# A change to a kernel

A Trainium2 kernel in raw Bass. Each change is traced through the code before it is run; then its result is given, and at the end why.

## The inputs

The reference program's inputs, by name, type and shape:

~~~text
x: float32 [1354, 256]
adj: float32 [1354, 1354]
L0_gnn_Wq: float32 [256, 256]
L0_gnn_bq: float32 [256]
L0_gnn_Wk: float32 [256, 256]
L0_gnn_bk: float32 [256]
L0_gnn_Wv: float32 [256, 256]
L0_gnn_bv: float32 [256]
L1_gnn_W_sa: float32 [256, 256]
L1_gnn_a_sa: float32 [1, 512]
L1_gnn_W_gcnb: float32 [256, 256]
L1_gnn_b_gcnb: float32 [256]
L1_gnn_Wa: float32 [1, 512]
L1_gnn_ba: float32 [1]
L1_gnn_Wb: float32 [1, 512]
L1_gnn_bb: float32 [1]
L2_gnn_W: float32 [256, 256]
L2_gnn_b: float32 [256]
L3_gnn_W: float32 [256, 256]
L3_gnn_U: float32 [256, 256]
~~~

## The kernel

This version passes the check below. Parts that the changes do not touch are left out, as marked.

~~~python
from contextlib import ExitStack
import concourse.bass as bass
from concourse import mybir
ALU = mybir.AluOpType
ACT = mybir.ActivationFunctionType
F32 = mybir.dt.float32
F32R = mybir.dt.float32r
AX_X = mybir.AxisListType.X
P = 128
N = 1354
D = 256
C = D // P
NB = -(-N // P)
# ... lines 14 to 16 left out
WA = D + 4
BANK = 512
SCORE_CHUNKS = [(0, 452), (452, 452), (904, N - 904)]
PAIRS = (NB + 1) // 2
XB = 3
PER_BANK = 4
P_CHUNKS = [(b * BANK, min((b + 1) * BANK, N)) for b in range(XB)]
# ... lines 24 to 29 stand in the diff
HALF_SCALE = 0.5 * D ** -0.5
def graph_layers_kernel(nc, x, adj, adjT, wq, wk, wvT, wsa, wgcn, w2, w3, w3T, u3T, asa, cols, rows, eye, out):
    with ExitStack() as ctx:
        def sb(name, shape, dt=F32):
            return ctx.enter_context(nc.sbuf_tensor(name, shape, dt))
        def ps(name, shape):
            return ctx.enter_context(nc.psum_tensor(name, shape, F32))
        def sem(name):
            return ctx.enter_context(nc.semaphore(name))
# ... lines 39 to 46 left out
        v_hi = sb("v_hi", [P, NB, W], F32R)
        v_lo = sb("v_lo", [P, NB, W], F32R)
        wa_hi = sb("wa_hi", [P, C, WA], F32R)
# ... lines 50 to 63 stand in the diff
        wlr = sb("wlr", [P, C, 2])
        bqk = sb("bqk", [P, C])
        bqc = sb("bqc", [P, 1])
        bq_rep = sb("bq_rep", [P, C, P])
        ident = sb("ident", [P, P])
# ... lines 69 to 82 left out
        vb_buf = sb("vb_buf", [P, 2, D])
        stats = sb("stats", [P, 6])
        mv = sb("mv", [P, 2])
        veps = sb("veps", [P, 1])
# ... lines 87 to 93 stand in the diff
        r_all = sb("r_all", [P, NB])
        mx3 = sb("mx3", [P, 4])
        mx = sb("mx", [P, 1])
# ... lines 97 to 111 left out
        slb = a_buf[0]
        s_pair = [s_buf, a_buf[1]]
        def h_block(i, layer):
# ... lines 115 to 122 stand in the diff
                      for h in (h_hi, h_lo)]
        wq_sb, wk_sb, w3T_sb, u3T_sb, gq, uw = [
            adjT_sb[:, n // 2, (n % 2) * C * D:(n % 2 + 1) * C * D].rearrange("p (c n) -> p c n", c=C)
            for n in range(6)]
        bv_row, b2_row, bg_row, bab = rows_sb[:, 0:D], rows_sb[:, D:2 * D], rows_sb[:, 2 * D:3 * D], rows_sb[:, 3 * D:]
        bq_col, bk_col = cols_sb[:, 0, :], cols_sb[:, 1, :]
        ps_s = ps("ps_s", [P, 3, BANK])
        ps_x = ps("ps_x", [P, XB, BANK])
        ps_o = ps("ps_o", [P, BANK])
        ps_t = ps("ps_t", [P, BANK])
        ps_pair = [ps_o, ps_t]
# ... lines 134 to 140 stand in the diff
        adj_in = [sem("adj_in0"), sem("adj_in1")]
        out_sent = sem("out_sent")
        passed = sem("passed")
        consts_set, pads_set, ident_in = sem("consts_set"), sem("pads_set"), sem("ident_in")
        prep_mm, prep_cp, prep_v = sem("prep_mm"), sem("prep_cp"), sem("prep_v")
        cols_in, wv_in, uw_set, gram_set = sem("cols_in"), sem("wv_in"), sem("uw_set"), sem("gram_set")
        w_hi_set, w_lo_set = sem("w_hi_set"), sem("w_lo_set")
        stats_done, mv_done, veps_set, ln_done = sem("stats_done"), sem("mv_done"), sem("veps_set"), sem("ln_done")
        z_done, zt_done, hhi_done, hlo_done = sem("z_done"), sem("zt_done"), sem("hhi_done"), sem("hlo_done")
        proj_done, biased = sem("proj_done"), sem("biased")
        vhi_done, vlo_done = sem("vhi_done"), sem("vlo_done")
        t_done, thi_done, tlo_done = sem("t_done"), sem("thi_done"), sem("tlo_done")
        scored, added, maxed, shifted, nb_done = (sem("scored"), sem("added"), sem("maxed"), sem("shifted"),
                                                  sem("nb_done"))
        exp_done, p_done, p_end_done, pt_done = sem("exp_done"), sem("p_done"), sem("p_end_done"), sem("pt_done")
        phi_done, plo_done, agg_done = sem("phi_done"), sem("plo_done"), sem("agg_done")
# ... lines 157 to 162 stand in the diff
                                                         sem("exp1_done"))
        nonzero_done, deg_mm = sem("nonzero_done"), sem("deg_mm")
        phi1_done, plo1_done, ahi_done, alo_done = sem("phi1_done"), sem("plo1_done"), sem("ahi_done"), sem("alo_done")
        xa_done, xb_done, t1_done = sem("xa_done"), sem("xb_done"), sem("t1_done")
        zz_done, t2_done, ez_done = sem("zz_done"), sem("t2_done"), sem("ez_done")
        al_set, ral_done, sal_done, z1_done, th_done, half_done, counted = (
            sem(n) for n in ("al_set", "ral_done", "sal_done", "z1_done", "th_done", "half_done", "counted"))
        x1_added, deg_done, mask2_done, agg2_done, x2_added = (sem("x1_added"), sem("deg_done"), sem("mask2_done"),
                                                               sem("agg2_done"), sem("x2_added"))
        from_one = [agg_done, proj_done, x1_added, agg2_done, ln_done, mv_done, th_done, vlo_done, x_added, hlo_done,
# ... lines 173 to 177 left out
        def wait(eng, s, value):
            if not (isinstance(value, int) and value <= 0):
                eng.wait_ge(s, value + 1 if any(s is t for t in from_one) else value)
# ... lines 181 to 190 left out
        def _(sp):
            def weight(dst, src, signal):
                sp.dma_start(dst, src.rearrange("(c p) n -> p c n", p=P)).then_inc(signal, 16)
            def x_part(part):
                b0, b1 = X_PARTS[part]
                sp.dma_start(x_sb[:, b0:b1, :],
                             x[b0 * P:b1 * P, :].rearrange("(b p) d -> p b d", p=P)).then_inc(x_in[part], 16)
            sp.dma_start(cols_sb[:, :, :], cols).then_inc(cols_in, 16)
# ... lines 199 to 203 left out
            sp.dma_start(ident[:, :], eye).then_inc(ident_in, 16)
            x_part(2)
            sp.wait_ge(pads_set, 1)
            sp.dma_start(x_sb[0:LAST, NB - 1, :], x[(NB - 1) * P:N, :]).then_inc(x_in[-1], 16)
            weight(w3T_sb[:, :, :], w3T, lw_in)
            weight(u3T_sb[:, :, :], u3T, lw_in)
            sp.dma_start(rows_sb[:, :], rows.partition_broadcast(P)).then_inc(v_in, 16)
            sp.dma_start(asa_sb[:, :, :], asa.partition_broadcast(P)).then_inc(v_in, 16)
            def adj_rows(i, u, half, a):
                base = 6 * a if u == 0 else 5 * a
                if a == 0:
                    if not isinstance(i, int) or i >= 2:
                        wait_apart(sp, added, 3 * i - 3)
                        wait_apart(sp, nonzero_done, i - 1)
                elif not isinstance(i, int) or i >= 2:
                    wait(sp, p_done, (XB - 1) * (i - 1))
                    wait_apart(sp, p_end_done, i - 1)
                sp.dma_start(a_buf[u][:, 0:N], adj[bass.ds(i * P, P), :]).then_inc(adj_in[u], 16)
            def adj_last(a):
                if a == 0:
                    wait(sp, added, 3 * (NB - 2))
                    wait(sp, nonzero_done, NB - 2)
                else:
                    wait(sp, p_done, (XB - 1) * (NB - 2))
                    wait(sp, p_end_done, NB - 2)
                sp.dma_start(a_buf[0][0:LAST, 0:N], adj[(NB - 1) * P:N, :]).then_inc(adj_in[0], 16)
            adj_rows(0, 0, 0, 0)
            adj_rows(1, 1, 0, 0)
            weight(wsa_sb[:, :, 0:D], wsa, v_in)
            weight(wg_sb[:, :, 0:D], wgcn, v_in)
            with sp.Fori(1, (NB - 1) // 2, 1) as k:
                for u in range(2):
                    adj_rows(2 * k + u, u, k, 0)
            adj_last(0)
            sp.wait_ge(prep_mm, 5)
            sp.wait_ge(w_lo_set, 2)
# ... lines 240 to 246 stand in the diff
            adj_rows(1, 1, 0, 1)
            with sp.Fori(1, (NB - 1) // 2, 1) as k:
                for u in range(2):
                    adj_rows(2 * k + u, u, k, 1)
            adj_last(1)
            def send(i):
                wait(sp, x_added, NB + i + 1)
                sp.dma_start(out[bass.ds(i * P, P), :], x_sb[:, i, :]).then_inc(out_sent, 16)
            with sp.Fori(0, NB - 1, 1) as i:
                send(i)
            wait(sp, x_added, 2 * NB)
            sp.dma_start(out[(NB - 1) * P:N, :], x_sb[0:LAST, NB - 1, :]).then_inc(out_sent, 16)
            sp.wait_ge(out_sent, 16 * NB)
        @block.gpsimd
        def _(pool):
# ... lines 262 to 266 left out
            def ln(i, base):
                wait_apart(pool, mv_done, base + i + 1)
                pool.tensor_scalar(veps[:, :], mv[:, 1:2], EPS, None, ALU.add).then_inc(veps_set, 1)
                pool.tensor_scalar(negmean[:, :], mv[:, 0:1], -1.0, None, ALU.mult)
# ... lines 271 to 273 left out
                pool.tensor_tensor(mr_all[:, i, 0:1], negmean[:, :], mr_all[:, i, 1:2], ALU.mult).then_inc(ln_done, 1)
            start_counts(pool, ln_done, x1_added)
            for part, (b0, b1) in enumerate(X_PARTS):
                b1 = NB if part == len(X_PARTS) - 1 else b1
                wait(pool, mv_done, b1)
                pool.tensor_scalar(mr_all[:, b0:b1, 1], mr_all[:, b0:b1, 1], EPS, None, ALU.add)
                pool.tensor_scalar(mr_all[:, b0:b1, 0], mr_all[:, b0:b1, 0], -1.0, None,
                                   ALU.mult).then_inc(veps_set, 1)
                pool.wait_ge(veps_set, part + 1)
                pool.tensor_tensor(mr_all[:, b0:b1, 1], mr_all[:, b0:b1, 1], mhalf[:, 0:1].broadcast_to((P, b1 - b0)),
                                   ALU.pow).then_inc(rstd_set, 1)
                pool.wait_ge(rstd_set, part + 1)
                pool.tensor_tensor(mr_all[:, b0:b1, 0], mr_all[:, b0:b1, 0], mr_all[:, b0:b1, 1],
                                   ALU.mult).then_inc(ln_done, b1 - b0)
            def count(i, rows):
                wait(pool, counted, i + 1)
                wait(pool, nonzero_done, i + 1)
                pool.tensor_tensor(cnt[0:rows, 0:N], f(cnt[0:rows, 0:N]), f(m_tmp[0:rows, 0:N]),
                                   ALU.add).then_inc(counted, 1)
# ... lines 293 to 296 left out
            pool.tensor_tensor(x_sb[:, :, :], x_sb[:, :, :], bv_row.unsqueeze(1).broadcast_to((P, NB, D)),
                               ALU.add).then_inc(bv_added, 1)
# ... lines 299 to 304 left out
                ln(i, NB)
            def sums(i, u, j0=0, j1=NB):
                if not isinstance(i, int) or i >= 2:
# ... lines 308 to 314 stand in the diff
                pool.tensor_tensor(at_lo[:, :], adjT_sb[:, i, :], f(at_hi[:, :]), ALU.subtract).then_inc(alo_done, 1)
            def add_half(i):
# ... lines 317 to 322 stand in the diff
            sums(0, 0, EARLY, NB).then_inc(sums_done, 1)
            sums(1, 1).then_inc(sums_done, 1)
            adj_lo(1)
            sums(2, 0).then_inc(sums_done, 1)
            def step1(i, u):
                inside = not isinstance(i, int)
                if inside or i + 3 < NB:
                    sums(i + 3, 1 - u).then_inc(sums_done, 1)
                if inside or i + 2 < NB:
                    adj_lo(i + 2)
# ... lines 333 to 338 stand in the diff
                step1(2 * k + 2, 0)
            for i in range(NB - 4, NB):
                step1(i, i % 2)
# ... lines 342 to 344 left out
            def plus_eye(i, u, half_i):
                wait(pool, adj_in[u], 16 * (half_i + 1 + (6 if u == 0 else 5)))
                pool.tensor_tensor(a_buf[u][:, bass.ds(i * P, P)], a_buf[u][:, bass.ds(i * P, P)], ident[:, :],
                                   ALU.add).then_inc(eye_added, 1)
            def times_s(i, u):
                for b, (at, end) in enumerate(P_CHUNKS[:-1]):
                    wait(pool, exp_done, XB * (NB + i) + b + 1)
                    pool.tensor_tensor(p_buf[:, at:end], p_buf[:, at:end], a_buf[u][:, at:end],
                                       ALU.mult).then_inc(p_done, 1)
# ... lines 354 to 361 left out
            pool.tensor_tensor(a_buf[0][:, (NB - 1) * P:N], a_buf[0][:, (NB - 1) * P:N], ident[:, 0:LAST],
                               ALU.add).then_inc(eye_added, 1)
# ... lines 364 to 366 left out
        def _(act):
            start_counts(act, th_done, t1_done)
            def split_w(dst, src):
                act.activation(dst, src, ACT.Copy).then_inc(w_hi_set, 1)
            def h_hi_part(i, layer):
# ... lines 372 to 374 left out
                act.activation(h_block(i, layer)[0], ps_x[:, i % 2, 0:D].rearrange("p (c n) -> p c n", c=C),
                               ACT.Relu).then_inc(hhi_done, 1)
            def z(i, layer):
                wait(act, ln_done, layer * NB + i + 1)
                if i >= 2:
                    wait(act, zt_done, layer * NB + i - 1)
# ... lines 381 to 394 stand in the diff
                h_hi_part(0, layer)
                z(2, layer)
                h_hi_part(1, layer)
                z(3, layer)
            def project_all(layer, others={}):
                for i in range(NB + 1):
                    if i in others:
                        others[i]()
                    if i + 2 < NB:
                        h_hi_part(i + 2, layer)
                    if i >= 1:
                        values(i - 1, layer)
                    if i + 4 < NB:
                        z(i + 4, layer)
            def t_hi_part(pair, n, a):
                wait(act, t_done, a * PAIRS + pair + 1)
                for c in range(C):
                    src = ps_t[:, c * D:c * D + n]
                    if a == 0:
                        ins = act.activation(t_hi[:, c, 0:n], src, ACT.Identity, bias=bqk[:, c:c + 1])
                    else:
                        ins = act.activation(t_hi[:, c, 0:n], src, ACT.Copy)
                ins.then_inc(thi_done, 1)
            def exp(i, u, a):
                wait(act, nb_done, a * NB + i + 1)
                wait(act, pt_done, XB * (a * NB + i))
                for b, (at, end) in enumerate(P_CHUNKS):
                    act.activation(p_buf[:, at:end], s_buf[:, at:end], ACT.Exp, bias=nb[:, 0:1],
                                   scale=1.0 if a else 2.0, accum_out=rowsum3[:, u, b:b + 1]).then_inc(exp_done, 1)
            def p_hi_part(i, a):
                for b in range(XB):
                    n = min(PER_BANK, NB - PER_BANK * b) * P
# ... lines 427 to 430 left out
                    act.activation(pt_hi[:, b * BANK:b * BANK + n], ps_x[:, b, 0:n], ACT.Copy).then_inc(phi_done, 1)
# ... lines 432 to 457 left out
            split_w(wb_hi[:, :, :], wv_sb[:, :, :])
            z(3, 0)
            def split_gq():
                act.wait_ge(prep_cp, 4)
                split_w(wa_hi[:, :, 0:D], gq)
            project_all(0, {2: split_gq, T_STEP + 1: lambda: t_hi_part(0, 2 * P, 0)})
            act.wait_ge(prep_mm, 4)
            act.activation(uw, ps_o[:, :].rearrange("p (c n) -> p c n", c=C), ACT.Copy).then_inc(uw_set, 1)
            def weights1():
                act.wait_ge(prep_v, 6)
                wait(act, proj_done, NB)
# ... lines 469 to 475 stand in the diff
                act.wait_ge(prep_mm, 5)
                act.activation(gram[:, :, :], ps_o[:, :].rearrange("p (c n) -> p c n", c=C),
                               ACT.Copy).then_inc(gram_set, 1)
            attention(0, set_gram, weights1)
            def adj_hi(i):
                wait(act, ahi_used, i)
                wait(act, alo_done, i)
                act.activation(at_hi[:, :], adjT_sb[:, i, :], ACT.Copy).then_inc(ahi_done, 1)
# ... lines 484 to 491 stand in the diff
                wait(act, plo1_done, i)
                act.activation(pt_hi[:, :], s_pair[u][:, :], ACT.Exp, scale=-1.0 / TINY).then_inc(phi1_done, 1)
                act.activation(p_buf[:, :], s_pair[u][:, :], ACT.Exp, scale=-1.0 / TINY).then_inc(exp1_done, 1)
            def gate_exp(i):
                wait(act, zz_done, 2 * i + 2)
                wait(act, al_set, 2 * i)
                act.activation(ez[:, :], zzb[:, :], ACT.Exp, scale=-1.0).then_inc(ez_done, 1)
            def t1(i, u):
                wait(act, sal_done, i + 1)
                wait(act, z1_done, i)
                act.activation(t1_buf[:, :], ps_xa[u][:, 0:D], ACT.Copy, scale=sal[:, 0:1]).then_inc(t1_done, 1)
            def tanh(i, u):
                wait(act, z1_done, i + 1)
                wait(act, x1_added, i)
                act.activation(th_buf[:, :], t2_buf[:, u, :], ACT.Tanh, scale=0.5).then_inc(th_done, 1)
                wait(act, th_done, i + 1)
# ... lines 508 to 513 stand in the diff
                gate_exp(i)
                if inside or i + 1 < NB:
                    exp1(i + 1, 1 - u)
                t1(i, u)
# ... lines 518 to 529 left out
            split_w(wa_hi[:, :, 0:D], w2_sb[:, :, :])
            first_h(2)
            gate_exp(NB - 1)
            project_all(2, {1: lambda: t1(NB - 1, 0), 2: lambda: tanh(NB - 1, 0)})
# ... lines 534 to 536 left out
            split_w(wa_hi[:, :, 0:D], gram[:, :, :])
            split_w(wb_hi[:, :, 0:D], w3_sb[:, :, :])
# ... lines 539 to 541 left out
            project_all(3, {T_STEP + 1: lambda: t_hi_part(0, 2 * P, 1)})
            attention(1)
        @block.vector
        def _(dve):
            def split_w(dst, src, hi, n):
                dve.wait_ge(w_hi_set, n)
                dve.tensor_tensor(dst, src, f(hi), ALU.subtract).then_inc(w_lo_set, 1)
# ... lines 549 to 554 left out
            def h_lo_part(i, layer):
                wait(dve, hhi_done, layer * NB + i + 1)
                hi, lo = h_block(i, layer)
                dve.scalar_tensor_tensor(out=lo, in0=ps_x[:, i % 2, 0:D].rearrange("p (c n) -> p c n", c=C),
                                         scalar=0.0, in1=f(hi), op0=ALU.max, op1=ALU.subtract).then_inc(hlo_done, 1)
            def bias(i):
# ... lines 561 to 576 stand in the diff
                    wait(dve, vhi_done, (4 * NB if layer else 0) + i + 1)
                    if layer == 0:
                        dve.tensor_scalar(r_all[:, i:i + 1], bank[:, D:D + 1], bqc[:, 0:1], None, ALU.add)
                    dve.tensor_tensor(v_lo[:, i, 0:D], bank[:, 0:D], f(v_hi[:, i, 0:D]),
                                      ALU.subtract).then_inc(vlo_done, 1)
                else:
                    wait(dve, vhi_done, 3 * NB + i + 1)
                    dve.tensor_tensor(v_lo[:, i, 0:D], vb_buf[:, u, :], f(v_hi[:, i, 0:D]),
                                      ALU.subtract).then_inc(vlo_done, 1)
# ... lines 586 to 588 left out
            def project_all(layer, others={}):
                for i in range(NB + 1):
                    if i in others:
                        others[i]()
                    if i + 2 < NB:
                        h_lo_part(i + 2, layer)
                    if i < NB and layer == 2:
                        bias(i)
                    if i >= 1:
                        v_lo_part(i - 1, layer)
            def t_lo_part(pair, n, a):
                wait(dve, thi_done, a * PAIRS + pair + 1)
                for c in range(C):
                    src = ps_t[:, c * D:c * D + n]
                    if a == 0:
                        ins = dve.scalar_tensor_tensor(out=t_lo[:, c, 0:n], in0=src, scalar=bqk[:, c:c + 1],
                                                       in1=f(t_hi[:, c, 0:n]), op0=ALU.add, op1=ALU.subtract)
                    else:
                        ins = dve.tensor_tensor(t_lo[:, c, 0:n], src, f(t_hi[:, c, 0:n]), ALU.subtract)
                ins.then_inc(tlo_done, 1)
            def mask_rows(i, u, half_i, a):
# ... lines 610 to 614 left out
                else:
                    wait(dve, eye_added, i + 1)
                    dve.tensor_scalar(m_buf[u][:, 0:N], a_buf[u][:, 0:N], 0.0, -BIG, ALU.is_le,
                                      ALU.mult).then_inc(mask3_done, 1)
            def add_adj(i, u, half_i, a):
# ... lines 620 to 625 left out
                for n, (at, size) in enumerate(SCORE_CHUNKS):
                    wait_apart(dve, scored, 3 * (a * NB + i) + n + 1)
                    dve.tensor_tensor_reduce(s_buf[:, at:at + size], ps_s[:, n, 0:size],
                                             extra[:, at:at + size] if a == 0 else f(extra[:, at:at + size]),
                                             1.0, -3.4e38, ALU.add, ALU.max, mx3[:, n:n + 1]).then_inc(added, 1)
# ... lines 631 to 633 left out
                if a == 0:
                    r = r_all[:, bass.ds(i, 1)]
                    dve.tensor_scalar(mr[:, :], mx[:, :], r, None, ALU.add).then_inc(shifted, 1)
                    wait(dve, shifted, i + 1)
                    dve.tensor_scalar(nb[:, :], mr[:, :], r, -2.0, ALU.subtract, ALU.mult).then_inc(nb_done, 1)
                else:
                    dve.tensor_scalar(nb[:, :], mx[:, :], -1.0, None, ALU.mult).then_inc(nb_done, 1)
            def times_s(i, u, a):
                if a:
# ... lines 643 to 645 left out
                    dve.tensor_tensor(p_buf[:, at:end], p_buf[:, at:end], a_buf[u][:, at:end],
                                      ALU.mult).then_inc(p_end_done, 1)
            def p_lo_part(i, a):
                for b in range(XB):
                    n = min(PER_BANK, NB - PER_BANK * b) * P
                    wait(dve, phi_done, XB * (a * NB + i) + b + 1)
                    dve.tensor_tensor(pt_lo[:, b * BANK:b * BANK + n], ps_x[:, b, 0:n],
                                      f(pt_hi[:, b * BANK:b * BANK + n]), ALU.subtract).then_inc(plo_done, 1)
            def add_out(i, u, a):
                wait(dve, exp_done, XB * (a * NB + i) + XB)
                wait(dve, rinv_done, a * NB + i)
                dve.tensor_reduce(rowsum[:, :], rowsum3[:, u, :], AX_X, ALU.add).then_inc(summed, 1)
# ... lines 658 to 662 left out
                dve.scalar_tensor_tensor(out=x_sb[:, i, :], in0=ps_o[:, 0:D], scalar=rinv[:, 0:1], in1=x_sb[:, i, :],
                                         op0=ALU.mult, op1=ALU.add).then_inc(x_added, 1)
# ... lines 665 to 711 left out
            dve.memset(halves[:, :], 0.5)
            dve.wait_ge(cols_in, 16)
            for c in range(C):
# ... lines 715 to 723 stand in the diff
                final = part == len(X_PARTS) - 1
                b1 = NB if final else b1
                dve.wait_ge(x_in[part], 32 if final else 16)
# ... lines 727 to 733 left out
            dve.tensor_scalar(wv_sb[:, :, D:D + 1], ps_x[:, 2, 0:C].unsqueeze(2), HALF_SCALE, None,
                              ALU.mult).then_inc(prep_cp, 1)
            first_h(0)
            dve.wait_ge(prep_mm, 2)
            dve.tensor_scalar(bqk[:, :], ps_x[:, 2, C:2 * C], HALF_SCALE, None, ALU.mult).then_inc(prep_cp, 1)
            dve.tensor_scalar(bqc[:, :], ps_x[:, 2, 2 * C:2 * C + 1], HALF_SCALE, None, ALU.mult).then_inc(prep_cp, 1)
            x_part_stats(1)
            split_w(wb_lo[:, :, :], wv_sb[:, :, :], wb_hi[:, :, :], 1)
            x_part_stats(2)
            def set_gq():
                dve.wait_ge(prep_mm, 3)
                dve.tensor_scalar(gq, ps_o[:, :].rearrange("p (c n) -> p c n", c=C), HALF_SCALE, None,
                                  ALU.mult).then_inc(prep_cp, 1)
            project_all(0, {1: set_gq, 4: lambda: split_w(wa_lo[:, :, 0:D], gq, wa_hi[:, :, 0:D], 2),
                            T_STEP + 1: lambda: t_lo_part(0, 2 * P, 0)})
            def weights1():
                dve.wait_ge(v_in, 64)
                for c in range(C):
# ... lines 752 to 767 stand in the diff
                if j1 < NB:
                    dve.wait_ge(early_sums, 1)
                else:
                    wait(dve, sums_done, i + 1)
                return dve.scalar_tensor_tensor(out=s_pair[u][:, at], in0=adjT_sb[:, i, at], scalar=0.0,
                                                in1=s_pair[u][:, at], op0=ALU.is_equal, op1=ALU.add)
# ... lines 774 to 776 left out
            project_all(1, {NB: masked_early})
            def leaky(i, u):
                wait(dve, masked_done, i + 1)
                dve.scalar_tensor_tensor(out=s_pair[u][:, :], in0=s_pair[u][:, :], scalar=0.01, in1=s_pair[u][:, :],
                                         op0=ALU.mult, op1=ALU.max).then_inc(leaky_done, 1)
# ... lines 782 to 785 left out
            def gates_in(i, u):
# ... lines 787 to 789 left out
                dve.tensor_tensor(zz[:, :], ps_xb[u][:, D:W], ext_all[:, i, :], ALU.add).then_inc(zz_done, 1)
                dve.tensor_tensor(t2_buf[:, u, :], ps_xb[u][:, 0:D], bg_row, ALU.add).then_inc(t2_done, 1)
                wait(dve, zz_done, 2 * i + 1)
                dve.tensor_scalar(zzb[:, :], zz[:, :], -87.0, None, ALU.max).then_inc(zz_done, 1)
            def gate(i, u):
# ... lines 795 to 797 left out
                dve.tensor_scalar(al[:, 0:2], ez[:, :], 1.0, None, ALU.add).then_inc(al_set, 1)
                dve.tensor_scalar(al[:, 2:3], ps_xa[u][:, D:D + 1], EPS, None, ALU.add).then_inc(al_set, 1)
# ... lines 800 to 804 left out
                dve.tensor_tensor(sal[:, :], ral[:, 0:1], ral[:, 2:3], ALU.mult).then_inc(sal_done, 1)
            def join(i, u):
                wait(dve, t1_done, i + 1)
                wait(dve, t2_done, i + 1)
                dve.scalar_tensor_tensor(out=t2_buf[:, u, :], in0=t2_buf[:, u, :], scalar=ral[:, 1:2], in1=t1_buf[:, :],
                                         op0=ALU.mult, op1=ALU.add).then_inc(z1_done, 1)
            def stats1(i):
                wait_apart(dve, x1_added, i + 1)
                ln_stats(i, 2 * NB)
# ... lines 814 to 819 left out
            def step1(i, u):
# ... lines 821 to 826 left out
                if inside or i >= 1:
                    stats1(i - 1)
                if inside or i + 1 < NB:
                    p1_lo(i + 1)
                join(i, u)
            step1(0, 0)
            with dve.Fori(0, (NB - 3) // 2, 1) as k:
# ... lines 834 to 852 stand in the diff
                dve.tensor_scalar(m_buf[u][:, :], adjT_sb[:, i, :], 0.0, None, ALU.not_equal).then_inc(mask2_done, 1)
            def out2(i, u):
                wait(dve, agg2_done, i + 1)
                dve.scalar_tensor_tensor(out=x_sb[:, i, :], in0=ps_pair[u][:, 0:D], scalar=rdeg[:, bass.ds(i, 1)],
                                         in1=x_sb[:, i, :], op0=ALU.mult, op1=ALU.add).then_inc(x2_added, 1)
                wait_apart(dve, x2_added, i + 1)
                ln_stats(i, 3 * NB)
            dve.wait_ge(deg_done, 2)
# ... lines 861 to 868 stand in the diff
                    out2(2 * k + u, u)
            mask2(NB - 1, 0)
            out2(NB - 3, 0)
# ... lines 872 to 874 left out
            project_all(3, {T_STEP + 1: lambda: t_lo_part(0, 2 * P, 1)})
            attention(1)
        @block.tensor
        def _(pe):
            start_counts(pe, agg_done, proj_done, agg2_done, hi_used, hi1_used, ahi_used)
            def weight_product(out_ap, lhsT, rhs):
                for m in range(C):
                    for c in range(C):
                        ins = pe.matmul(out_ap[:, m * D:(m + 1) * D], lhsT[:, c, m * P:(m + 1) * P], rhs[:, c, :],
                                        start=(c == 0), stop=(c == C - 1))
                ins.then_inc(prep_mm, 1)
            def transpose_z(i, layer):
# ... lines 887 to 890 left out
                for c in range(C):
                    ins = pe.transpose(ps_x[:, u, c * P:(c + 1) * P], z_buf[:, u, c * P:(c + 1) * P], ident[:, :])
                ins.then_inc(zt_done, 1)
            def weight_column(col, w, b):
                for m in range(C):
                    for c in range(C):
                        ins = pe.matmul(ps_x[:, 2, col + m:col + m + 1], w[:, c, m * P:(m + 1) * P], b[:, c:c + 1],
                                        start=(c == 0), stop=(c == C - 1))
                return ins
            pe.wait_ge(w_in, 32)
            pe.wait_ge(prep_v, 1)
# ... lines 902 to 907 left out
            for c in range(C):
                ins = pe.matmul(ps_x[:, 2, 2 * C:2 * C + 1], bq_rep[:, c, :], bk_col[:, c:c + 1],
                                start=(c == 0), stop=(c == C - 1))
# ... lines 911 to 923 stand in the diff
                    return ins
                if layer == 0:
# ... lines 926 to 940 stand in the diff
                else:
                    ins = product(bank[:, 0:D], h, [(w[0][:, 0:D], w[1][:, 0:D]) for w in wb])
                ins.then_inc(proj_done, 1)
            def project_all(layer, weights, others={}):
                pe.wait_ge(w_lo_set, weights)
                for i in range(NB):
                    if i + 2 < NB:
                        transpose_z(i + 2, layer)
                    project(i, layer)
                    if i in others:
                        others[i]()
            def make_t(pair, at, n, a):
                wait(pe, tlo_done, a * PAIRS + pair)
                for m in range(C):
                    for c in range(C):
                        ins = products(pe, ps_t[:, m * D:m * D + n],
                                       (wa_hi[:, c, m * P:(m + 1) * P], wa_lo[:, c, m * P:(m + 1) * P]),
                                       (hT[0][:, c, bass.ds(at, n)], hT[1][:, c, bass.ds(at, n)]), c == 0, c == C - 1)
                ins.then_inc(t_done, 1)
            def score(i, u, pair, a, first=False):
                wait(pe, tlo_done, a * PAIRS + pair + 1)
                mine = slice(u * P, (u + 1) * P)
                for n, (at, size) in enumerate(SCORE_CHUNKS):
                    if first and n == 1:
                        wait(pe, vlo_done, 5 * NB if a else NB)
                    wait(pe, added, 3 * (a * NB + i - 1) + n + 1)
                    for c in range(C):
                        ins = products(pe, ps_s[:, n, 0:size], (t_hi[:, c, mine], t_lo[:, c, mine]),
                                       (hT[0][:, c, at:at + size], hT[1][:, c, at:at + size]), c == 0, c == C - 1)
                    ins.then_inc(scored, 1)
            def transpose_p(i, a):
                for b in range(XB):
# ... lines 973 to 979 left out
                    n = min(PER_BANK, NB - PER_BANK * b)
                    for t in range(n):
                        j = PER_BANK * b + t
                        ins = pe.transpose(ps_x[:, b, t * P:(t + 1) * P], p_buf[:, j * P:(j + 1) * P], ident[:, :])
                    ins.then_inc(pt_done, 1)
            def weighted(out_ap, p, v, wait_lo, hi_sem):
                for j in range(NB):
                    at = slice(j * P, (j + 1) * P)
                    pe.matmul(out_ap, p[0][:, at], v[0](j), start=(j == 0), stop=False)
                    ins = pe.matmul(out_ap, p[0][:, at], v[1](j), start=False, stop=False)
                ins.then_inc(hi_sem, 1)
                wait_lo()
                for j in range(NB):
                    ins = pe.matmul(out_ap, p[1][:, j * P:(j + 1) * P], v[0](j), start=False, stop=(j == NB - 1))
                return ins
# ... lines 995 to 1003 left out
            def attention(a, after_first=None, before_last_lo=None):
                wait(pe, vlo_done, (5 * NB if a else NB) - 1)
# ... lines 1006 to 1024 left out
                aggregate(NB - 3, a)
                transpose_p(NB - 2, a)
                score(NB - 1, 0, PAIRS - 1, a)
                aggregate(NB - 2, a)
# ... lines 1029 to 1035 stand in the diff
            pe.wait_ge(prep_cp, 4)
            weight_product(ps_o, u3T_sb, w3T_sb)
            def layer3_weights():
                pe.wait_ge(uw_set, 1)
                weight_product(ps_o, w3T_sb, uw)
            def first_z(layer):
# ... lines 1042 to 1048 stand in the diff
                if later:
                    wait(pe, t2_done, i - 1)
                    wait(pe, zz_done, 2 * i - 2)
                weighted(ps_xb[u][:, 0:W], (at_hi, at_lo), (lambda j: g[0][:, j, :], lambda j: g[1][:, j, :]),
                         lambda: wait(pe, alo_done, i + 1), ahi_used).then_inc(xb_done, 1)
                if between:
                    between()
                wait(pe, phi1_done, i + 1)
                if later:
# ... lines 1058 to 1071 stand in the diff
                    aggregate1(2 * k + u, u)
            first_z(2)
# ... lines 1074 to 1080 stand in the diff
                    wait(pe, x2_added, i - 1)
                for j in range(NB):
                    for part in (v_hi, v_lo):
                        ins = pe.matmul(ps_pair[u][:, 0:D], m_buf[u][:, j * P:(j + 1) * P], part[:, j, 0:D],
                                        start=(j == 0 and part is v_hi), stop=(j == NB - 1 and part is v_lo))
                ins.then_inc(agg2_done, 1)
            wait(pe, vlo_done, 4 * NB)
            aggregate2(0, 0)
            aggregate2(1, 1)
            with pe.Fori(1, NB // 2, 1) as k:
                for u in range(2):
# ... lines 1092 to 1098 stand in the diff
    import numpy as _np
    import concourse.bacc as _bacc
    from concourse import mybir as _mybir
# ... lines 1102 to 1127 left out
~~~

## The check

Each version is built for the chip and then run in the instruction-level simulator with its race detector on. The run must end, and the outputs must be finite and agree with the reference within bounds. A version can fail by a data race, a semaphore race, a deadlock, NaN or inf, wrong values, a read of memory that it has not written, or a refusal by the build. The simulator fills memory that was never written with NaN and refuses most reads of bytes that still belong to an earlier tile.

## Change 1, to the kernel above

~~~diff
--- before.py
+++ after.py
@@ -24,6 +24,7 @@
 X_PARTS = [(0, 3), (3, 7), (7, NB - 1)]
 EPS = 1e-5
 BIG = 3.0e38
+LEFT_STEP = 6
 EARLY = NB - 3
 T_STEP = 5
 TINY = 2.0 ** -60
@@ -50,14 +51,11 @@
         wa_lo = sb("wa_lo", [P, C, WA], F32R)
         wb_hi = sb("wb_hi", [P, C, W], F32R)
         wb_lo = sb("wb_lo", [P, C, W], F32R)
-        wl_hi = sb("wl_hi", [P, C, P], F32R)
-        wl_lo = sb("wl_lo", [P, C, P], F32R)
         wv_sb = sb("wv_sb", [P, C, W])
         wsa_sb = sb("wsa_sb", [P, C, WA])
         wg_sb = sb("wg_sb", [P, C, W])
         gram = sb("gram", [P, C, D])
         x_stats = sb("x_stats", [P, NB, 6])
-        wl_sb = sb("wl_sb", [P, C, P])
         asa_sb = sb("asa_sb", [P, 2, D])
         rows_sb = sb("rows_sb", [P, 3 * D + 2])
         cols_sb = sb("cols_sb", [P, 6, C])
@@ -87,7 +85,7 @@
         mhalf = sb("mhalf", [P, 1])
         negmean = sb("negmean", [P, 1])
         mr_all = sb("mr_all", [P, NB, 2])
-        right_all = sb("right_all", [P, NB])
+        sides = sb("sides", [P, 2, NB])
         ext_all = sb("ext_all", [P, NB, 2])
         ones = sb("ones", [P, 1])
         halves = sb("halves", [P, 1])
@@ -115,8 +113,8 @@
             if layer in (0, 3):
                 return [t[:, :, i * P:(i + 1) * P] for t in hT]
             return [t[:, i % 3, :, :] for t in (h_hi, h_lo)]
-        def v_bank(i, layer):
-            return ps_s[:, i % 2 if layer == 1 else i % 3, :]
+        def v_bank(i):
+            return ps_s[:, i % 3, :]
         m_tmp, cnt = m_buf
         w2_sb, w3_sb = wv_sb[:, :, 0:D], wg_sb[:, :, 0:D]
         t_hi, t_lo = [h[:, 0:2, :, :].rearrange("p a c n -> p (a c n)").rearrange("p (c n) -> p c n", c=C)
@@ -134,7 +132,7 @@
         ps_g = [ps_t, ps_o]
         ps_xa = [ps_o[:, :], ps_s[:, 0, :]]
         ps_xb = [ps_t[:, :], ps_s[:, 1, :]]
-        ps_left = [ps_s[:, 2, :], ps_x[:, 2, :]]
+        LEFT_BANKS = [ps_x[:, 2, :], ps_s[:, 2, :], ps_x[:, 1, :]]
         x_in = [sem(f"x_in{part}") for part in range(len(X_PARTS))]
         w_in, v_in, lw_in, adjT_in = (sem(n) for n in ("w_in", "v_in", "lw_in", "adjT_in"))
         w2_in, w3_in = sem("w2_in"), sem("w3_in")
@@ -157,6 +155,7 @@
         hi_used, hi1_used, ahi_used = sem("hi_used"), sem("hi1_used"), sem("ahi_used")
         rinv_done, x_added = sem("rinv_done"), sem("x_added")
         rstd_set, early_sums = sem("rstd_set"), sem("early_sums")
+        left_done, slb_set = sem("left_done"), sem("slb_set")
         bv_added, summed = sem("bv_added"), sem("summed")
         eye_added, mask3_done = sem("eye_added"), sem("mask3_done")
         sums_done, masked_done, leaky_done, exp1_done = (sem("sums_done"), sem("masked_done"), sem("leaky_done"),
@@ -240,7 +239,7 @@
             sp.dma_start(adjT_sb[:, :, :], adjT.rearrange("b p n -> p b n")).then_inc(adjT_in, 16)
             sp.wait_ge(w_lo_set, 2)
             sp.dma_start(w2_sb, w2.rearrange("(c p) n -> p c n", p=P)).then_inc(w2_in, 16)
-            sp.wait_ge(w_lo_set, 5)
+            sp.wait_ge(w_lo_set, 4)
             sp.dma_start(w3_sb, w3.rearrange("(c p) n -> p c n", p=P)).then_inc(w3_in, 16)
             sp.wait_ge(exp1_done, NB)
             adj_rows(0, 0, 0, 1)
@@ -308,7 +307,7 @@
                     wait(pool, exp1_done, i - 1)
                 return pool.tensor_tensor(tiles(s_pair[u][:, :])[:, j0:j1, :],
                                           slb[:, bass.ds(i * P, P)].unsqueeze(1).broadcast_to((P, j1 - j0, P)),
-                                          right_all[:, j0:j1].unsqueeze(2).broadcast_to((P, j1 - j0, P)), ALU.add)
+                                          sides[:, 0, j0:j1].unsqueeze(2).broadcast_to((P, j1 - j0, P)), ALU.add)
             def adj_lo(i):
                 wait(pool, xb_done, i)
                 wait(pool, ahi_done, i + 1)
@@ -317,6 +316,7 @@
                 wait(pool, half_done, i + 1)
                 pool.tensor_tensor(x_sb[:, i, :], x_sb[:, i, :], th_buf[:, :], ALU.add).then_inc(x1_added, 1)
             adj_lo(0)
+            wait(pool, slb_set, 1)
             wait(pool, vlo_done, NB + 2 * EARLY)
             sums(0, 0, 0, EARLY).then_inc(early_sums, 1)
             wait(pool, vlo_done, 3 * NB)
@@ -333,6 +333,7 @@
                 if inside or i >= 1:
                     ln(i - 1, 2 * NB)
                 add_half(i)
+            wait(pool, slb_set, len(LEFT_BANKS))
             step1(0, 0)
             with pool.Fori(0, (NB - 5) // 2, 1) as k:
                 step1(2 * k + 1, 1)
@@ -381,14 +382,13 @@
                 act.activation(z_buf[:, i % 2, :], x_sb[:, i, :], ACT.Identity, bias=mr_all[:, i, 0:1],
                                scale=mr_all[:, i, 1:2]).then_inc(z_done, 1)
             def values(i, layer):
-                u, bank = i % 2, v_bank(i, layer)
+                u, bank = i % 2, v_bank(i)
                 if layer == 2:
                     wait(act, biased, i + 1)
                     act.activation(v_hi[:, i, 0:D], vb_buf[:, u, :], ACT.Copy).then_inc(vhi_done, 1)
                 else:
                     wait(act, proj_done, layer * NB + i + 1)
                     if layer == 1:
-                        act.activation(slb[:, i * P:(i + 1) * P], ps_left[u][:, 0:P], ACT.Copy, scale=TINY)
                         act.activation(g[0][:, i, :], ps_g[u][:, 0:W], ACT.Copy).then_inc(vhi_done, 1)
                     act.activation(v_hi[:, i, 0:D], bank[:, 0:D], ACT.Copy).then_inc(vhi_done, 1)
             def first_h(layer):
@@ -469,7 +469,6 @@
                 act.wait_ge(t_done, PAIRS)
                 split_w(wa_hi[:, :, :], wsa_sb[:, :, :])
                 split_w(wb_hi[:, :, :], wg_sb[:, :, :])
-                split_w(wl_hi[:, :, :], wl_sb[:, :, :])
                 z(0, 1)
                 z(1, 1)
             def set_gram():
@@ -484,8 +483,13 @@
             def first_adj():
                 act.wait_ge(adjT_in, 16)
                 adj_hi(0)
+            def copy_left(part):
+                n = min(PER_BANK, NB - PER_BANK * part) * P
+                act.wait_ge(left_done, part + 1)
+                act.activation(slb[:, part * BANK:part * BANK + n], LEFT_BANKS[part][:, 0:n],
+                               ACT.Copy).then_inc(slb_set, 1)
             first_h(1)
-            project_all(1, {2: first_adj})
+            project_all(1, {2: first_adj, LEFT_STEP + 2: lambda: copy_left(0)})
             def exp1(i, u):
                 wait(act, leaky_done, i + 1)
                 wait(act, hi1_used, i)
@@ -508,6 +512,8 @@
                 act.activation(th_buf[:, :], th_buf[:, :], ACT.Identity, bias=halves[:, 0:1],
                                scale=0.5).then_inc(half_done, 1)
             exp1(0, 0)
+            copy_left(1)
+            copy_left(2)
             adj_hi(1)
             def step1(i, u):
                 inside = not isinstance(i, int)
@@ -561,16 +567,16 @@
                 u = i % 2
                 wait(dve, proj_done, 2 * NB + i + 1)
                 wait(dve, vlo_done, 3 * NB + i - 1)
-                dve.tensor_tensor(vb_buf[:, u, :], v_bank(i, 2)[:, 0:D], b2_row, ALU.add).then_inc(biased, 1)
+                dve.tensor_tensor(vb_buf[:, u, :], v_bank(i)[:, 0:D], b2_row, ALU.add).then_inc(biased, 1)
             def v_lo_part(i, layer):
-                u, bank = i % 2, v_bank(i, layer)
+                u, bank = i % 2, v_bank(i)
                 if layer == 1:
                     wait(dve, vhi_done, NB + 2 * i + 1)
                     dve.tensor_tensor(g[1][:, i, :], ps_g[u][:, 0:W], f(g[0][:, i, :]), ALU.subtract).then_inc(
                         vlo_done, 1)
                     wait(dve, vhi_done, NB + 2 * i + 2)
-                    dve.tensor_scalar(right_all[:, bass.ds(i, 1)], bank[:, D:D + 1], TINY, None, ALU.mult)
-                    dve.tensor_tensor(ext_all[:, i, :], bank[:, D + 1:D + 3], bab, ALU.add)
+                    dve.tensor_scalar(sides[:, :, i], bank[:, D:D + 2], TINY, None, ALU.mult)
+                    dve.tensor_tensor(ext_all[:, i, :], bank[:, D + 2:WA], bab, ALU.add)
                     dve.tensor_tensor(v_lo[:, i, 0:D], bank[:, 0:D], f(v_hi[:, i, 0:D]),
                                       ALU.subtract).then_inc(vlo_done, 1)
                 elif layer in (0, 3):
@@ -715,9 +721,8 @@
                 dve.tensor_copy(bq_rep[:, c, :], bq_col[:, c:c + 1].broadcast_to((P, P)))
             dve.tensor_copy(wg_sb[:, :, D:D + 1], cols_sb[:, 2, :].unsqueeze(2))
             dve.tensor_copy(wg_sb[:, :, D + 1:W], cols_sb[:, 4, :].unsqueeze(2))
-            dve.tensor_copy(wsa_sb[:, :, D + 1:D + 2], cols_sb[:, 3, :].unsqueeze(2))
-            dve.tensor_copy(wsa_sb[:, :, D + 2:D + 3], cols_sb[:, 5, :].unsqueeze(2))
-            dve.memset(wsa_sb[:, :, D + 3:WA], 0.0).then_inc(prep_v, 1)
+            dve.tensor_copy(wsa_sb[:, :, D + 2:D + 3], cols_sb[:, 3, :].unsqueeze(2))
+            dve.tensor_copy(wsa_sb[:, :, D + 3:WA], cols_sb[:, 5, :].unsqueeze(2)).then_inc(prep_v, 1)
             start_counts(dve, rinv_done, plo_done, mv_done, vlo_done, x_added, hlo_done, t2_done, zz_done)
             def x_part_stats(part):
                 b0, b1 = X_PARTS[part]
@@ -752,16 +757,14 @@
                     for s in range(2):
                         dve.wait_ge(prep_v, 1 + 2 * c + s)
                         dve.tensor_tensor_reduce(vb_buf[:, s, :], wsa_sb[:, c, 0:D],
-                                                 asa_sb[:, s, :], 1.0, 0.0, ALU.mult, ALU.add,
+                                                 asa_sb[:, 1 - s, :], 1.0, 0.0, ALU.mult, ALU.add,
                                                  wlr[:, c, s:s + 1]).then_inc(prep_v, 1)
                 dve.wait_ge(prep_v, 5)
-                dve.tensor_copy(wl_sb[:, :, :], wlr[:, :, 0:1].broadcast_to((P, C, P)))
-                dve.tensor_copy(wsa_sb[:, :, D:D + 1], wlr[:, :, 1:2]).then_inc(prep_v, 1)
+                dve.tensor_copy(wsa_sb[:, :, D:D + 2], wlr[:, :, :]).then_inc(prep_v, 1)
             def split_weights1():
                 dve.wait_ge(prep_v, 6)
                 split_w(wa_lo[:, :, :], wsa_sb[:, :, :], wa_hi[:, :, :], 3)
                 split_w(wb_lo[:, :, :], wg_sb[:, :, :], wb_hi[:, :, :], 4)
-                split_w(wl_lo[:, :, :], wl_sb[:, :, :], wl_hi[:, :, :], 5)
             attention(0, weights1, split_weights1, lambda: first_h(1))
             def masked(i, u, j0=0, j1=NB):
                 at = slice(j0 * P, j1 * P)
@@ -834,19 +837,18 @@
                 step1(2 * k + 1, 1)
                 step1(2 * k + 2, 0)
             step1(NB - 2, 1)
-            split_w(wa_lo[:, :, 0:D], w2_sb[:, :, :], wa_hi[:, :, 0:D], 6)
+            split_w(wa_lo[:, :, 0:D], w2_sb[:, :, :], wa_hi[:, :, 0:D], 5)
             first_h(2)
             gates_in(NB - 1, 0)
             def end_gates():
                 gate(NB - 1, 0)
-                stats1(NB - 2)
             def degrees():
                 dve.wait_ge(deg_mm, 1)
                 dve.tensor_copy(deg[:, 0:NB - 1], ps_x[:, 2, 0:NB - 1])
                 dve.tensor_copy(deg[0:LAST, NB - 1:NB], ps_x[0:LAST, 2, NB - 1:NB]).then_inc(deg_done, 1)
                 dve.wait_ge(deg_done, 1)
                 dve.reciprocal(rdeg[:, :], deg[:, :]).then_inc(deg_done, 1)
-            project_all(2, {1: end_gates, 2: lambda: join(NB - 1, 0), 4: lambda: stats1(NB - 1), 6: degrees})
+            project_all(2, {0: end_gates, 1: lambda: stats1(NB - 2), 2: lambda: join(NB - 1, 0), 4: lambda: stats1(NB - 1), 6: degrees})
             def mask2(i, u):
                 if not isinstance(i, int) or i >= 2:
                     wait(dve, agg2_done, i - 1)
@@ -861,8 +863,8 @@
             wait(dve, exp1_done, NB)
             mask2(0, 0)
             mask2(1, 1)
-            split_w(wa_lo[:, :, 0:D], gram[:, :, :], wa_hi[:, :, 0:D], 7)
-            split_w(wb_lo[:, :, 0:D], w3_sb[:, :, :], wb_hi[:, :, 0:D], 8)
+            split_w(wa_lo[:, :, 0:D], gram[:, :, :], wa_hi[:, :, 0:D], 6)
+            split_w(wb_lo[:, :, 0:D], w3_sb[:, :, :], wb_hi[:, :, 0:D], 7)
             with dve.Fori(0, (NB - 3) // 2, 1) as k:
                 for u in range(2):
                     mask2(2 * k + u + 2, u)
@@ -911,13 +913,13 @@
             ins.then_inc(prep_mm, 1)
             weight_product(ps_o, wq_sb, wk_sb)
             def project(i, layer):
-                u, bank = i % 2, v_bank(i, layer)
+                u, bank = i % 2, v_bank(i)
                 wait(pe, hlo_done, layer * NB + i + 1)
                 if layer != 1 and i >= 3:
                     wait(pe, vlo_done, {0: 0, 2: 3 * NB, 3: 4 * NB}[layer] + i - 2)
                 hi, lo = h_block(i, layer)
-                h, wa, wb, wl = ([(w[0][:, c, :], w[1][:, c, :]) for c in range(C)]
-                                 for w in ((hi, lo), (wa_hi, wa_lo), (wb_hi, wb_lo), (wl_hi, wl_lo)))
+                h, wa, wb = ([(w[0][:, c, :], w[1][:, c, :]) for c in range(C)]
+                             for w in ((hi, lo), (wa_hi, wa_lo), (wb_hi, wb_lo)))
                 def product(out_ap, lhs, rhs):
                     for c in range(C):
                         ins = products(pe, out_ap, lhs[c], rhs[c], c == 0, c == C - 1)
@@ -926,15 +928,12 @@
                     ins = product(bank[:, 0:W], h, wb)
                 elif layer == 1:
                     if i >= 2:
-                        wait(pe, vhi_done, NB + 2 * (i - 2) + 1)
-                    product(ps_left[u][:, 0:P], wl, h)
-                    if i >= 2:
                         wait(pe, vlo_done, NB + 2 * (i - 2) + 1)
                     if i == 1:
                         wait(pe, x_added, NB)
                     product(ps_g[u][:, 0:W], h, wb)
-                    if i >= 2:
-                        wait(pe, vlo_done, NB + 2 * (i - 2) + 2)
+                    if i >= 3:
+                        wait(pe, vlo_done, NB + 2 * (i - 3) + 2)
                     ins = product(bank[:, 0:WA], h, wa)
                 elif layer == 2:
                     ins = product(bank[:, 0:D], h, [(w[0][:, 0:D], w[1][:, 0:D]) for w in wa])
@@ -1029,7 +1028,7 @@
                 transpose_p(NB - 1, a)
                 aggregate(NB - 1, a, before_last_lo)
             def first_t(a):
-                pe.wait_ge(w_lo_set, 8 if a else 2)
+                pe.wait_ge(w_lo_set, 7 if a else 2)
                 make_t(0, 0, 2 * P, a)
             project_all(0, 1, {T_STEP: lambda: first_t(0)})
             pe.wait_ge(lw_in, 32)
@@ -1042,7 +1041,14 @@
                 transpose_z(0, layer)
                 transpose_z(1, layer)
             attention(0, layer3_weights, lambda: first_z(1))
-            project_all(1, 5)
+            def lay_left(part):
+                blocks = range(part * PER_BANK, min((part + 1) * PER_BANK, NB))
+                wait(pe, vlo_done, NB + 2 * (blocks[-1] + 1))
+                for n, j in enumerate(blocks):
+                    ins = pe.transpose(LEFT_BANKS[part][:, n * P:(n + 1) * P],
+                                       sides[:, 1, j:j + 1].broadcast_to((P, P)), ident[:, :])
+                ins.then_inc(left_done, 1)
+            project_all(1, 4, {LEFT_STEP: lambda: lay_left(0)})
             def aggregate1(i, u, between=None):
                 later = not isinstance(i, int) or i >= 2
                 wait(pe, ahi_done, i + 1)
@@ -1058,14 +1064,17 @@
                     wait(pe, t1_done, i - 1)
                 weighted(ps_xa[u][:, 0:W], (pt_hi, pt_lo), (lambda j: v_hi[:, j, :], lambda j: v_lo[:, j, :]),
                          lambda: wait(pe, plo1_done, i + 1), hi1_used).then_inc(xa_done, 1)
-            wait(pe, vhi_done, 3 * NB)
+            pe.wait_ge(slb_set, 1)
             pe.wait_ge(counted, NB + 1)
             for j in range(NB):
                 w = min(P, N - j * P)
                 ins = pe.matmul(ps_x[0:w, 2, j:j + 1], f(cnt[:, j * P:j * P + w]), ones[:, :], start=True, stop=True)
             ins.then_inc(deg_mm, 1)
+            lay_left(1)
             wait(pe, vlo_done, 3 * NB - 1)
-            aggregate1(0, 0, lambda: wait(pe, vlo_done, 3 * NB))
+            def rest_of_left():
+                lay_left(2)
+            aggregate1(0, 0, rest_of_left)
             aggregate1(1, 1)
             with pe.Fori(1, (NB - 1) // 2, 1) as k:
                 for u in range(2):
@@ -1074,7 +1083,7 @@
             aggregate1(NB - 1, 0)
             wait(pe, t1_done, NB - 1)
             wait(pe, t2_done, NB - 1)
-            project_all(2, 6)
+            project_all(2, 5)
             def aggregate2(i, u):
                 wait(pe, mask2_done, i + 1)
                 if not isinstance(i, int) or i >= 2:
@@ -1092,7 +1101,7 @@
                     aggregate2(2 * k + u, u)
             first_z(3)
             aggregate2(NB - 1, 0)
-            project_all(3, 8, {T_STEP: lambda: first_t(1)})
+            project_all(3, 7, {T_STEP: lambda: first_t(1)})
             attention(1)
 _INS = ["x", "adj", "adjT", "wq", "wk", "wvT", "wsa", "wgcn", "w2", "w3", "w3T", "u3T", "asa", "cols", "rows", "eye"]
 def kernel(**inputs):
~~~

### Trace

1. The hunks in order.
- Constants: LEFT_STEP=6 is new.
- Buffers: wl_hi, wl_lo, wl_sb are dropped. right_all becomes sides [P,2,NB], a shrink in total.
- v_bank now uses ps_s bank i%3 for every layer. ps_left is replaced by LEFT_BANKS = ps_x[2], ps_s[2], ps_x[1].
- Semaphores left_done and slb_set are new.
- SP: the w3 wait goes from 5 to 4.
- Pool: sums reads sides[:,0]. Waits on slb_set 1 and 3 are new.
- ACT: the slb copy leaves values, the wl split goes, and copy_left(0..2) is added.
- DVE: v_lo_part writes sides[:, :, i] and ext_all from D+2:WA. The wsa columns move, asa is indexed 1-s, and the split counts drop by one. end_gates moves to step 0, and stats1(NB - 2), until now called in it, stays at step 1 as its own entry.
- PE: the wl product is removed and the bank wait becomes i-3. lay_left is added, `wait(pe, vhi_done, 3 * NB)` becomes `pe.wait_ge(slb_set, 1)`, and the w_lo counts are renumbered.

2. Columns. NB=11, D=256, WA=260. The s=0 reduction now uses asa[1] (right) and s=1 uses asa[0] (left). `wsa_sb[:, :, D:D + 2]` takes both, so bank column 256 is right and 257 is left. sides[:,0] is right, read by sums; sides[:,1] is left, read by lay_left. The gates sit at 258 and 259, and `bank[:, D + 2:WA]` is two wide. All four extra columns are written: prep_v counts 1, then 5, then 6, as ACT's wait on 6 needs. Values agree.

3. Does the transpose give the old layout? The input is sides[:,1,j] repeated over 128 columns, so out[m,n] is left of node j*128+n in every partition m. The removed product of a replicated wl with h gave the same. TINY is applied once, in sides; copy_left has no scale. Input, identity and output are all fp32, as for z_buf. The step-0 dimension is a free dimension. Part 2 has n=384 and ends at 1408. Legal and consistent.

4. Renumbering. w_lo_set now runs: wb 1, gq 2, wsa 3, wg 4, w2 5, gram 6, w3 7. The PE waits 4, 5, 7 match. SP's w3 DMA overwrites wg_sb after 4, which is the wg split. ACT's w_hi_set has one fewer increment too, and DVE's 5, 6, 7 match.

5. Could the new waits deadlock? ACT reaches copy_left(0) at its step 8, after values(6). PE runs lay_left(0) after project(6), waiting for vlo count NB+8, which is v_lo_part(3) at DVE step 4. Pool then needs slb_set 1 and vlo NB+16 (v_lo_part(7), DVE step 8) before early_sums. DVE's masked_early waits for that at step 11, which is later. ACT's exp1(0,0) needs leaky, which needs sums(0), issued before Pool's wait on slb_set 3. lay_left(2) needs vlo 3*NB, which DVE gives after masked_early. No cycle.

6. lay_left(0) writes ps_x[2]. Its former user is transpose_p in attention 0. project(1) holds `wait(pe, x_added, NB)`, and DVE issued its p_lo work before the additions to x; the p_lo work depends on phi_done. The bank is free. The degree matmuls reuse ps_x[2] after slb_set 1, which signals completion of ACT's read. Closed.

7. lay_left(1) writes ps_s[2]. Which project uses of that bank come before it? v_bank gives i%3, so i=2, 5, 8 use ps_s[2]. Block 8 is the last. Its readers are:
- ACT `act.activation(v_hi[:, i, 0:D], bank[:, 0:D], ACT.Copy)`, whose increment brings vhi to NB+18;
- DVE `dve.tensor_scalar(sides[:, :, i], bank[:, D:D + 2], ...)`, the ext_all add and the v_lo subtract, the last bringing vlo to NB+18.
(The vlo counts here leave out the one that wait adds and start_counts supplies.)

8. Does PE hold vlo NB+18 before lay_left(1)?
- `wait(pe, vlo_done, NB + 2 * (blocks[-1] + 1))` with blocks 4..7 gives NB+16, only v_lo_part(7).
- project(10), ps_g reuse: NB+2*8+1 = NB+17. That is the g[1] subtraction of block 8, issued before the block's bank reads on DVE.
- project(10), bank reuse: NB+2*7+2 = NB+16.
- project(10), hlo: h_lo_part(10,1) runs at DVE step 8, before v_lo_part(8) at step 9.
None reaches NB+18.

9. Do other waits carry it? `pe.wait_ge(slb_set, 1)` comes from ACT step 8, before values(7), so it says nothing about values(8). `pe.wait_ge(counted, NB + 1)`: count increments from Pool depend on nonzero_done of attention 0, and the printed Pool code from adj_lo(0) onward has none of them, so they precede that point; they do not depend on v_lo_part(8). The last transpose_z of this layer is block 10, issued before project(8). The removed wait on vhi 3*NB would have covered ACT's read, though not DVE's. `wait(pe, vlo_done, 3 * NB - 1)` stands after lay_left(1). So the four transposes into ps_s[2] are unordered against the block 8 reads: ACT's v_hi copy and DVE's three instructions. Between vlo NB+17 and the transposes PE still has project(10) and eleven small matmuls, so the values probably come out right by timing, but no semaphore states the order. The Trainium skill's PSUM page says to guard by bank and quadrant with semaphores, and that a TensorE write meeting a ScalarE or VectorE read in one bank is a collision.

10. Remaining places. lay_left(2) writes ps_x[1], last used by transpose_z(9,1); hlo for block 9 was waited in project(9), and the DVE h_lo instruction follows hhi, so both readers are done. It waits vlo 3*NB, so all of sides is complete. aggregate1(1,1) overwrites ps_s[0] and ps_s[1] after that same wait, covering blocks 9 and 10. aggregate1(0,0) uses ps_t, freed by 3*NB-1, and ps_o after its earlier g read. Moving end_gates to step 0 only needs ez of block 10, which ACT issues before its project_all(2). These close.

11. Weighing. Columns, layout, counts and progress hold. The one fault is lay_left(1): it waits for the blocks it reads but not for block 8, which still occupies the bank it writes. The missing order exists on every schedule. Forecast: the race detector reports PE's write of ps_s[2] against the ACT or DVE read of block 8, before any value is compared.

Verdict before the run: it fails with a data race (chance of passing: 10 in 100).

### Result

The version failed with a data race.

~~~text
PsumBankConflict: PSUM bank conflict (core 0): PE WRITE(ps_s) and the earlier Activation READ(ps_s) both use PSUM bank 2, partitions 0-31, and nothing orders them: the earlier instruction is Activation instruction #159 and engine PE is only synchronized with Activation instructions through #158.
Prior Instruction I-874 : ACT Activation out=[dt.float32r@v_hi_set+2064:[[2838, 128], [1, 256]]] in=[dt.float32@ps_s_set+1024:[[1536, 128], [1, 256]], 0, 1, 0] func=ActivationFunctionType.Copy  update:S[vhi_done]++1
Current Instruction I-3374 :  PE Matmult wait:S[vlo_done]>=28 out=[dt.float32@ps_s_set+1024:[[1536, 128], [1, 128]]] in=[dt.float32@ident_set:[[128, 128], [1, 128]], dt.float32@sides_set+15:[[22, 128], [0, 128]]] start_tensor_calc=True stop_tensor_calc=True is_transpose=True tile_size=(128, 128) tile_position=(0, 0) 
~~~

## Trying a fix

Steps 7 to 9 found it. PE instruction I-3374 is the first transpose of `lay_left(1)`; its `vlo_done` >= 28 is NB + 16 plus one. Activation #159, I-874, is block 8's `v_hi` copy; #158 is its `g` copy. The bank needs NB + 18 before the write.

~~~diff
--- before.py
+++ after.py
@@ -1071,4 +1071,5 @@
                 ins = pe.matmul(ps_x[0:w, 2, j:j + 1], f(cnt[:, j * P:j * P + w]), ones[:, :], start=True, stop=True)
             ins.then_inc(deg_mm, 1)
+            wait(pe, vlo_done, NB + 2 * (NB - 2))
             lay_left(1)
             wait(pe, vlo_done, 3 * NB - 1)
~~~

Block 8's final DVE subtraction supplies NB + 18, follows its other DVE bank reads and waits for ACT's `v_hi` copy, so one PE wait orders all four readers. DVE reaches it at step 9, before `masked_early` at step 11, and it needs nothing from `lay_left(1)`: no cycle appears. Banks of parts 0 and 2 are already released. The remaining risk is a second fault hidden by this early stop, in the moved gates or left-out lines. Chance of passing: 88 in 100.

The patched version passed the check.

The pass confirms the cause. `NB + 2 * (NB - 2)` is 29, the count that block 8's last DVE subtraction brings, so the patch cures the fault with the exact order needed; the patched version was not run on a chip. It gives up any overlap of `lay_left(1)` with block 8's bank reads. Moving `lay_left(1)` below `wait(pe, vlo_done, 3 * NB - 1)`, a count of 32, would also order it, but asks for a later count than the bank needs.

## Why change 1 failed

The deciding rule is the check's: accesses to one PSUM bank and partitions by two engines need an order. The Trainium skill's PSUM page makes real overlap a collision on the chip. The transposes also write the columns that block 8's readers read, so one that ran ahead of a read would change what it reads. Whether these overlap is unsettled, since `project(10)` and the degree matmuls come between (not run).

Before the change, layer 1's `v_bank` used only banks 0 and 1 of `ps_s`. Bank 2 held `ps_left[0]`, and no transpose wrote it after `project(10)`.

The trace in hindsight. The forecast was right. Step 8 decided it: no wait before `lay_left(1)` reaches NB + 18. The failing run settles steps 7 to 9 for the Activation read; DVE's reads stay unnamed in it.

Step 10 is false in "only needs ez of block 10": `gate` also reads `ps_xa[u][:, D:D + 1]`, so it needs `aggregate1(NB - 1, 0)` finished too. Its waits are left out, so that closure was partly a guess. The patched version passed with the moved gates in place.

Step 3's "all fp32, as for z_buf" rests on a left-out declaration for `z_buf`; `sides` and `ident` default to F32 in print. Step 9's reading of `counted` leans partly on left-out lines. Its timing remark, "probably come out right", is not run.

To carry over. When a new matmul or transpose borrows a rotating PSUM bank, check its wait against the last block that occupied that bank and all its readers, separately from the wait for the blocks it reads.
